# A change to a kernel

A Trainium2 kernel in raw Bass. Each change is traced through the code before it is run; then its result is given, and at the end why.

## The inputs

From the reference program:

~~~python
kernel_name = 'mk_prb_d1_jaxref_r4_950e2f'
_drawn_inputs = setup_inputs
def setup_inputs(seed: int=0):
    np.random.seed(seed)
    _w = jnp.asarray
    def _L0_attn_setup():
        import jax, jax.numpy as jnp
        import numpy as np
        B, S, E, H = (4, 512, 256, 16)
        HD = E // H
        key = jax.random.key(seed)
        ks = jax.random.split(key, 5)
        scale = 1.0 / np.sqrt(E)
        x = jax.random.normal(ks[0], (B, S, E), dtype=jnp.float32)
        Wqkv = jax.random.uniform(ks[1], (E, 3 * E), dtype=jnp.float32, minval=-scale, maxval=scale)
        bqkv = jax.random.uniform(ks[2], (3 * E,), dtype=jnp.float32, minval=-scale, maxval=scale)
        Wout = jax.random.uniform(ks[3], (E, E), dtype=jnp.float32, minval=-scale, maxval=scale)
        bout = jax.random.uniform(ks[4], (E,), dtype=jnp.float32, minval=-scale, maxval=scale)
        return {'x': x, 'Wqkv': Wqkv, 'bqkv': bqkv, 'Wout': Wout, 'bout': bout}
    _L0_attn_in = _L0_attn_setup()
    def _L0_ffn_setup():
        import jax, jax.numpy as jnp
        import numpy as np
        B, S, H, F, E = (4, 512, 256, 1024, 8)
        key = jax.random.key(seed)
        ks = jax.random.split(key, 8)
        s = 1.0 / np.sqrt(H)
        sf = 1.0 / np.sqrt(F)
        return {'x': jax.random.normal(ks[0], (B, S, H), jnp.float32), 'wr': jax.random.uniform(ks[1], (H, E), jnp.float32, -s, s), 'br': jax.random.uniform(ks[2], (E,), jnp.float32, -s, s), 'w1': jax.random.uniform(ks[3], (E, H, F), jnp.float32, -s, s), 'b1': jax.random.uniform(ks[4], (E, F), jnp.float32, -s, s), 'w2': jax.random.uniform(ks[5], (E, F, H), jnp.float32, -sf, sf), 'b2': jax.random.uniform(ks[6], (E, H), jnp.float32, -sf, sf)}
    _L0_ffn_in = _L0_ffn_setup()
    _d = {'L0_attn_x': _L0_attn_in['x'], 'L0_attn_Wqkv': _L0_attn_in['Wqkv'], 'L0_attn_bqkv': _L0_attn_in['bqkv'], 'L0_attn_Wout': _L0_attn_in['Wout'], 'L0_attn_bout': _L0_attn_in['bout'], 'L0_ffn_wr': _L0_ffn_in['wr'], 'L0_ffn_br': _L0_ffn_in['br'], 'L0_ffn_w1': _L0_ffn_in['w1'], 'L0_ffn_b1': _L0_ffn_in['b1'], 'L0_ffn_w2': _L0_ffn_in['w2'], 'L0_ffn_b2': _L0_ffn_in['b2']}
    _x0 = _d['L0_attn_x']
    _d['L0_attn_x'] = jax.random.normal(jax.random.fold_in(jax.random.key(seed), 1), (1, 4096, 256), dtype=_x0.dtype)
    del _x0
    return _d
def setup_inputs(seed=0):
    import zlib
    import numpy as np
    out = dict(_drawn_inputs(seed))
    spreads = {}
    factors = {'L0_attn_Wqkv': 6.394, 'L0_ffn_b1': 4.473, 'L0_ffn_b2': 3.143, 'L0_attn_bout': 3.301}
    for name, (base, spread) in spreads.items():
        noise = np.random.default_rng([zlib.crc32(name.encode()), seed]).standard_normal(out[name].shape)
        drawn = base * np.exp(spread * noise) if base else spread * noise
        out[name] = jnp.asarray(drawn.astype(out[name].dtype))
    for name, factor in factors.items():
        out[name] = (out[name] * factor).astype(out[name].dtype)
    return out
~~~

## The kernel

This version passes the check below. Parts that the changes do not touch are left out, as marked.

~~~python
import concourse.bass as bass
from concourse import mybir
from contextlib import ExitStack
F32 = mybir.dt.float32
BF16 = mybir.dt.bfloat16
I32 = mybir.dt.int32
ACT = mybir.ActivationFunctionType
ALU = mybir.AluOpType
X_AXIS = mybir.AxisListType.X
P = 128
S = 4096
E = 256
H = 16
D = E // H
KH = E // P
TILES = S // P
EPS = 1e-5
PARTS = 3
SPLIT_ROWS = 6 * D
SHIFT_ROWS = SPLIT_ROWS + PARTS
QB = 512
NQB = S // QB
UNITS = H * NQB
QT = QB // P
KT = S // P
KCHUNK = 1024
NKC = S // KCHUNK
CHUNKS = QT * NKC
ITEMS = CHUNKS + 1
BATCH = 8
NBATCH = KT // BATCH
PBUFS = 16
STBUFS = 3
VCOL = 32
KBUFS = 3
DMA = 16
QUERY_GROUPS = ((0, 3, 0), (3, 2, 1), (5, 1, 2))
KEY_GROUPS = ((0, 3, 0), (3, 2, 0), (5, 1, 0))
N_EXPERTS = 8
F = 1024
FT = F // P
RB = 256
RT = RB // P
BLOCKS = S // RB + N_EXPERTS - 1
SLOTS = BLOCKS * RB
COUNT_STEPS = S // RB
def wait(engine, sem, value):
    if not isinstance(value, int) or value > 0:
        engine.wait_ge(sem, value)
def wait_alone(engine, sem, value, turns):
    wait(engine, sem, value)
    engine.sem_inc(turns, 1)
def ring_base(step):
    return 0 if isinstance(step, int) and step == -2 else 33 + ITEMS * step
def build(nc, x, w_qk, w_vr, b_qk, b_vr, w_out, b_out, w1, b1, w2, b2,
          c_ident, c_identb, c_sel, c_before, c_ones, c_route, c_tokens, out):
    ctx = ExitStack()
    with ctx:
        def sb(name, shape, dtype=F32):
            return ctx.enter_context(nc.sbuf_tensor(name, shape, dtype))
        def sem(name):
            return ctx.enter_context(nc.semaphore(name))
        q_parts = nc.dram_tensor("q_parts", (H, PARTS, D, S), BF16).ap()
        k_parts = nc.dram_tensor("k_parts", (H, PARTS, D, S), BF16).ap()
        xn_rows = nc.dram_tensor("xn_rows", (S, E), F32).ap()
        slot_tokens = nc.dram_tensor("slot_tokens", (SLOTS, 1), I32).ap()
        y_rows = nc.dram_tensor("y_rows", (SLOTS, E), F32).ap()
        x_sb = sb("x_sb", [P, TILES, E])
# ... lines 69 to 88 left out
        before = sb("before", [P, P])
# ... lines 90 to 109 left out
        slot_tok = sb("slot_tok", [P, SLOTS // P], I32)
        gather_now = sb("gather_now", [P, 2, RT], I32)
        keys = sb("keys", [P, KBUFS * S], BF16)
        q_max = sb("q_max", [P, 2, QB], BF16)
        q_exp = sb("q_exp", [P, 2, QB], BF16)
        v_unit = sb("v_unit", [P, 2, KT, VCOL])
        pv_sb = sb("pv_sb", [P, QB])
        chunk_max = sb("chunk_max", [P, QT, NKC])
        neg_max = sb("neg_max", [P, 2, QT])
        rest = sb("rest", [P, 2, QT])
        max_parts = sb("max_parts", [P, PARTS * QT], BF16)
        max_rows = sb("max_rows", [PARTS * QT, 2, P], BF16)
        inv_sum = sb("inv_sum", [P, QT])
        wqk_sb = sb("wqk_sb", [P, KH, 2 * E])
        wvr_sb = sb("wvr_sb", [P, KH, E + N_EXPERTS])
        wout_sb = sb("wout_sb", [P, KH, E])
        bqk_sb = sb("bqk_sb", [P, 4])
        bvr_sb = sb("bvr_sb", [P, E + N_EXPERTS])
        bout_sb = sb("bout_sb", [P, E])
        ident = sb("ident", [P, P])
        identb = sb("identb", [P, P], BF16)
        sel = sb("sel", [P, D + 1])
        stats = sb("stats", [P, TILES, 6])
        mean_var = sb("mean_var", [P, TILES, 2])
        var_eps = sb("var_eps", [P, TILES])
        std = sb("std", [P, TILES])
        rstd = sb("rstd", [P, TILES])
        newton = sb("newton", [P, TILES])
        newton2 = sb("newton2", [P, TILES])
        qk_f32 = sb("qk_f32", [P, 2, 512])
        qk_rest = sb("qk_rest", [P, 2, 512])
        qk_stage = sb("qk_stage", [P, 2, PARTS, 512], BF16)
        scores = sb("scores", [P, KT, N_EXPERTS])
        oT = sb("oT", [P, 2, KH, P])
        ring = ctx.enter_context(nc.psum_tensor("ring", [P, 2, 2, 512], F32))
        st = ctx.enter_context(nc.psum_tensor("st", [P, STBUFS, 512], F32))
        pv = ctx.enter_context(nc.psum_tensor("pv", [P, 512], F32))
        def bank(n):
            return ring[:, n // 2, n % 2, :]
        x_loaded = [sem(f"x_loaded{c}") for c in range(4)]
        w_loaded = sem("w_loaded")
        vec = sem("vec")
        var_ready = sem("var_ready")
# ... lines 153 to 170 left out
        qe_loaded = [sem(f"qe_loaded{n}") for n in range(2)]
        ones_ready = sem("ones_ready")
        ring_full = sem("ring_full")
        ring_free = sem("ring_free")
        st_ready = sem("st_ready")
        exp_done = sem("exp_done")
        pv_done = sem("pv_done")
        pv_copied = sem("pv_copied")
        neg_ready = sem("neg_ready")
        pool_own = sem("pool_own")
        parts_ready = sem("parts_ready")
        inv_ready = sem("inv_ready")
        v_unit_ready = sem("v_unit_ready")
        bias_added = sem("bias_added")
        ot_ready = sem("ot_ready")
        ot_copied = sem("ot_copied")
        proj_ready = sem("proj_ready")
        proj_added = sem("proj_added")
        out_stored = sem("out_stored")
        xn_stored = sem("xn_stored")
        one_hot_ready = sem("one_hot_ready")
        ranks_ready = sem("ranks_ready")
        ranks_copied = sem("ranks_copied")
        slots_ready = sem("slots_ready")
        zeroed = sem("zeroed")
# ... lines 196 to 202 left out
        xgT_ready = sem("xgT_ready")
        xgT_copied = sem("xgT_copied")
        h_ready = sem("h_ready")
        gelu_done = sem("gelu_done")
        y_ready = sem("y_ready")
        y_copied = sem("y_copied")
        y_stored = [sem(f"y_stored{n}") for n in range(2)]
        y_back_ready = [sem(f"y_back_ready{c}") for c in range(4)]
        summed = sem("summed")
        xv = x.rearrange("(t p) e -> p t e", p=P)
        outv = out.rearrange("(t p) e -> p t e", p=P)
        CH = TILES // 4
        W_LOADS = 14
        W_BLOCK = 4 * DMA
        QK_LOADS = 3 * DMA
        QE_LOADS = 2 * QK_LOADS
        block = ctx.enter_context(nc.Block())
        @block.sync
        def _(sp):
            for c in range(4):
                sp.dma_start(x_sb[:, c * CH:(c + 1) * CH, :], xv[:, c * CH:(c + 1) * CH, :]).then_inc(x_loaded[c], 16)
            sp.dma_start(ident[:, :], c_ident).then_inc(w_loaded, 16)
            sp.dma_start(identb[:, :], c_identb).then_inc(w_loaded, 16)
            sp.dma_start(wvr_sb[:, :, :], w_vr.rearrange("(k p) n -> p k n", p=P)).then_inc(w_loaded, 16)
            sp.dma_start(bvr_sb[:, :], b_vr.partition_broadcast(P)).then_inc(w_loaded, 16)
            sp.dma_start(wqk_sb[:, :, :], w_qk.rearrange("(k p) n -> p k n", p=P)).then_inc(w_loaded, 16)
            sp.dma_start(bqk_sb[:, :], b_qk).then_inc(w_loaded, 16)
            sp.dma_start(sel[:, :], c_sel).then_inc(w_loaded, 16)
            sp.dma_start(wout_sb[:, :, :], w_out.rearrange("(k p) n -> p k n", p=P)).then_inc(w_loaded, 16)
            sp.dma_start(bout_sb[:, :], b_out.partition_broadcast(P)).then_inc(w_loaded, 16)
            sp.dma_start(before[:, :], c_before).then_inc(w_loaded, 16)
            sp.dma_start(ones[:, :], c_ones).then_inc(w_loaded, 16)
            sp.dma_start(route_c[:, :], c_route.partition_broadcast(P)).then_inc(w_loaded, 16)
            sp.dma_start(tokens[:, :], c_tokens).then_inc(w_loaded, 16)
            sp.dma_start(b1_all[:, :], b1).then_inc(w_loaded, 16)
            for c in range(4):
                sp.wait_ge(xn_ready, (c + 1) * CH)
                sp.dma_start(xn_rows.rearrange("(t p) e -> p t e", p=P)[:, c * CH:(c + 1) * CH, :],
                             xn[:, c * CH:(c + 1) * CH, :]).then_inc(xn_stored, 16)
            sp.wait_ge(zeroed, 1)
            sp.dma_start(slot_tokens.rearrange("(p c) o -> p (c o)", p=P), no_tokens[:, :]).then_inc(slots_zeroed, 16)
            def store_parts(nc_, mt):
                dst = (q_parts, q_parts, k_parts, k_parts)[mt]
                h0 = 8 * (mt % 2)
                wait_alone(sp, part3_ready, 4 * nc_ + mt + 1, sp_turns)
                for part in range(PARTS):
                    sp.dma_start(dst[h0:h0 + 8, part, :, bass.ds(nc_ * 512, 512)],
                                 qk_stage[:, mt % 2, part, :]).then_inc(stored[mt % 2], 16)
# ... lines 251 to 255 left out
            def load_keys(head, at, signal):
                for g, n, part in KEY_GROUPS:
                    sp.dma_start(keys[g * D:(g + n) * D, at:at + S],
                                 k_parts[head, part:part + n, :, :].rearrange("a d s -> (a d) s")).then_inc(signal, 16)
            def load_queries(unit, to, signal):
                src = q_parts[bass.ds((unit >> 3) & 15, 1), :, :, bass.ds((unit & 7) * QB, QB)]
                for g, n, part in QUERY_GROUPS:
                    one = src[:, part:part + 1, :, :].rearrange("h a d s -> (h a) d s")
                    sp.dma_start(to[g * D:(g + n) * D, :], one.to_broadcast([n, D, QB])).then_inc(signal, 16)
            load_keys(0, 0, k_first)
            load_queries(0, q_max[:, 0, :], qm_loaded[0])
            load_queries(1, q_max[:, 1, :], qm_loaded[1])
            load_keys(1, S, k_loaded)
            def step(i, t, keys_too=True, exp=True, ahead=True):
                s = 2 * i + t
                if keys_too:
                    wait_alone(sp, k_loaded, QK_LOADS + QK_LOADS * s, sp_turns)
                    wait_alone(sp, st_ready, KT * s, sp_turns)
                    eighth = (s & 7) * 512
                    slot = ((s >> 3) + 2) % KBUFS
                    for g, n, part in KEY_GROUPS:
                        sp.dma_start(keys[g * D:(g + n) * D, bass.ds(slot * S + eighth, 512)],
                                     k_parts[bass.ds(((s >> 3) + 2) & 15, 1), part:part + n, :, bass.ds(eighth, 512)]
                                     .rearrange("h a d s -> (h a d) s")).then_inc(k_loaded, 16)
                if exp:
                    wait_alone(sp, st_ready, KT * s, sp_turns)
                    load_queries(s + 1, q_exp[:, 1 - t, :], qe_loaded[1 - t])
                if ahead:
                    wait_alone(sp, ring_full, ring_base(s), sp_turns)
                    load_queries((s + 3) & 127, q_max[:, 1 - t, :], qm_loaded[1 - t])
                if exp:
                    at = CHUNKS // 2 if ahead or (isinstance(s, int) and s == -1) else 0
                    wait(sp, ring_free, ring_base(s) + at + 1)
                    for part in range(PARTS):
                        sp.dma_start(q_exp[SPLIT_ROWS + part:SPLIT_ROWS + part + 1, 1 - t, :]
                                     .rearrange("a (q c) -> a q c", q=QT),
                                     max_rows[part * QT:(part + 1) * QT, 1 - t, :]).then_inc(qe_loaded[1 - t], 16)
            wait(sp, ring_full, 16)
            load_queries(2, q_max[:, 0, :], qm_loaded[0])
# ... lines 295 to 301 left out
            sp.dma_start(slot_tok[:, :], slot_tokens.rearrange("(c p) o -> p (c o)", p=P),
                         allow_slow_non_contiguous=True).then_inc(slot_tok_loaded, 16)
            with sp.Fori(TILES + 2, 63) as i:
                step(i, 0)
# ... lines 306 to 309 left out
            def load_expert(b, t):
                e = sp.value_load(block_expert[0:1, bass.ds(b, 1)], min_val=0, max_val=N_EXPERTS - 1)
                sp.dma_start(w1_sb[:, t, :, :], w1[bass.ds(e, 1), :, :, :].rearrange("x p k f -> (x p) k f")).then_inc(w_ready[t], 16)
                sp.dma_start(w2_sb[:, t, :, :], w2[bass.ds(e, 1), :, :, :].rearrange("x p f e -> (x p) f e")).then_inc(w_ready[t], 16)
                sp.dma_start(b1_sb[:, t, :], b1_all[:, bass.ds(e * FT, FT)]).then_inc(w_ready[t], 16)
                sp.dma_start(b2_sb[:, t, :], b2[bass.ds(e, 1), :].rearrange("x e -> (x e)").partition_broadcast(P)).then_inc(w_ready[t], 16)
            def expert_step(b, t, load=True):
                wait_alone(sp, y_copied, b + 1, sp_turns)
                sp.dma_start(y_rows[bass.ds(b * RB, RB), :].rearrange("(r p) e -> p r e", p=P), y_sb[:, t, :, :]).then_inc(y_stored[t], 16)
                if load:
                    load_expert(b + 2, t)
# ... lines 321 to 334 left out
        def _(pe):
            pe.wait_ge(w_loaded, W_LOADS * 16)
            def value_tile(kt):
                wait(pe, tr_copied, kt // 2 + 1)
                wait(pe, v_copied, kt - 2)
                for k in range(KH):
                    last = nc.tensor.matmul(st[:, kt % STBUFS, 0:E + N_EXPERTS], xnT[:, k, kt * P:(kt + 1) * P],
                                            wvr_sb[:, k, :], start=(k == 0), stop=(k == KH - 1))
                last.then_inc(v_ready, 1)
            for n in range(TILES // 2):
                pe.wait_ge(xn_ready, 2 * n + 2)
                wait(pe, tr_copied, n - 3)
                for k in range(KH):
                    for u in range(2):
                        last = nc.tensor.transpose(bank(n % 4)[:, (2 * k + u) * P:(2 * k + u + 1) * P],
                                                   xn[:, 2 * n + u, k * P:(k + 1) * P], ident[:, :])
                last.then_inc(tr_ready, 1)
                if n:
                    value_tile(2 * n - 2)
# ... lines 354 to 356 left out
            def qk_item(c, mt):
                wait(pe, qk_copied, 4 * c + mt - 3)
                for k in range(KH):
                    last = nc.tensor.matmul(bank(mt), wqk_sb[:, k, mt * P:(mt + 1) * P],
                                            xnT[:, k, bass.ds(c * 512, 512)], start=(k == 0), stop=(k == KH - 1))
                last.then_inc(qk_ready, 1)
            for mt in range(4):
                qk_item(0, mt)
# ... lines 365 to 371 left out
            oh = one_hot[:, :, :].rearrange("p t e -> p (t e)")
            nc.tensor.matmul(pv[:, 0:KT * N_EXPERTS], before[:, :], oh, start=True, stop=True)
            nc.tensor.matmul(pv[:, KT * N_EXPERTS:], ones[:, :], oh, start=True, stop=True).then_inc(ranks_ready, 1)
            def max_chunk(s, t, c, n, par, key0):
                wait(pe, ring_free, n - 1)
                qt, kc = c // NKC, c % NKC
                for half in range(2):
                    last = nc.tensor.matmul(ring[:, par, half, :], q_max[0:SPLIT_ROWS, t, qt * P:(qt + 1) * P],
                                            keys[0:SPLIT_ROWS, bass.ds(key0 + kc * KCHUNK + half * 512, 512)],
                                            start=True, stop=True)
                last.then_inc(ring_full, 1)
            def aux(s, n, par, maxima, sums):
                wait(pe, ring_free, n - 1)
                if sums:
                    wait(pe, pv_copied, s)
                    for qt in range(QT):
                        last = nc.tensor.matmul(ring[:, par, 0, qt * VCOL:qt * VCOL + D + 1],
                                                pv_sb[:, qt * P:(qt + 1) * P], sel[:, :], start=True, stop=True)
                if maxima:
                    wait(pe, parts_ready, s + 2)
                    last = nc.tensor.transpose(ring[:, par, 1, :].bitcast(BF16)[0:PARTS * QT, 0:P],
                                               max_parts[:, :], identb[:, :])
                last.then_inc(ring_full, 1)
            def pv_batch(s, t, b):
                wait(pe, exp_done, KT * s + BATCH * (b + 1))
                if b == 0:
                    wait(pe, ranks_copied, 1)
                    wait(pe, pv_copied, s)
                    wait(pe, v_unit_ready, s + 1)
                for j in range(BATCH * b, BATCH * (b + 1)):
                    c = 32 * (j % 4)
                    last = nc.tensor.matmul(pv[c:c + VCOL, :], v_unit[:, t, j, :], probs[:, j % PBUFS, :],
                                            start=(j < 4), stop=(j >= KT - 4))
                last.then_inc(pv_done, 1)
            def step(i, t, maxima=True, exp=True, prev=True, aux_max=True, aux_sum=True, base=None):
                s = 2 * i + t
                base = ring_base(s) if base is None else base
                has_aux = aux_max or aux_sum
                if maxima:
                    wait(pe, qm_loaded[t], QK_LOADS * (i + 2))
                    wait(pe, k_first, QK_LOADS)
                    wait(pe, k_loaded, QK_LOADS if isinstance(s, int) and s < 2 else QK_LOADS * s)
                    max_keys = (((s + 2) >> 3) % KBUFS) * S
                if exp:
                    exp_keys = ((s >> 3) % KBUFS) * S
                    wait(pe, qe_loaded[t], QE_LOADS * (i + 1))
                k = 0
                first = (base % 2) if isinstance(base, int) else (1 + t) % 2
                for j in range(KT):
                    if exp:
                        if j == 0:
                            wait(pe, exp_done, KT * s - 1)
                        elif j == 1:
                            wait(pe, exp_done, KT * s)
                        elif j > 2:
                            wait(pe, exp_done, KT * s + j - 2)
                        nc.tensor.matmul(st[:, j % STBUFS, :], keys[0:SHIFT_ROWS, bass.ds(exp_keys + j * P, P)],
                                         q_exp[0:SHIFT_ROWS, t, :], start=True, stop=True).then_inc(st_ready, 1)
                    if j == 16 and has_aux:
                        aux(s, base + k, (first + k) % 2, aux_max, aux_sum)
                        k += 1
                    if maxima and j % 2 == 1:
                        max_chunk(s, t, j // 2, base + k, (first + k) % 2, max_keys)
                        k += 1
                    if j == 4 and prev:
                        pv_batch(s - 1, 1 - t, NBATCH - 1)
                    if j in (12, 20, 28) and exp:
                        pv_batch(s, t, (j - 12) // BATCH)
            step(-1, 0, exp=False, prev=False, aux_max=False, aux_sum=False)
            step(-1, 1, exp=False, prev=False, aux_sum=False)
            step(0, 0, prev=False, aux_sum=False)
            step(0, 1)
            with pe.Fori(1, 63) as i:
                step(i, 0)
                step(i, 1)
            END = ring_base(126)
            step(63, 0, maxima=False)
            step(63, 1, maxima=False, aux_max=False, base=END + 1)
            pv_batch(127, 1, NBATCH - 1)
            aux(128, END + 2, END % 2, False, True)
            def project(n):
                wait(pe, ot_copied, n + 1)
                wait(pe, proj_added, n - 1)
                for k in range(KH):
                    last = nc.tensor.matmul(bank(2 + n % 2)[:, 0:E], oT[:, n % 2, k, :], wout_sb[:, k, :],
                                            start=(k == 0), stop=(k == KH - 1))
                last.then_inc(proj_ready, 1)
            for n in range(TILES):
                wait(pe, ot_copied, n - 1)
                if n == 0:
                    pe.wait_ge(ring_free, END + 3)
                for k in range(KH):
                    last = nc.tensor.transpose(bank(n % 2)[:, k * P:(k + 1) * P], attn_out[:, n, k * P:(k + 1) * P], ident[:, :])
                last.then_inc(ot_ready, 1)
                if n:
                    project(n - 1)
            project(TILES - 1)
            def turn_block(b, t, i):
                wait(pe, gathered[t], RT * DMA * (i + 1))
                wait(pe, xgT_copied, b)
                for k in range(KH):
                    for r in range(RT):
                        last = nc.tensor.transpose(st[:, 0, (k * RT + r) * P:(k * RT + r + 1) * P],
                                                   xg[:, t, r, k * P:(k + 1) * P], ident[:, :])
                last.then_inc(xgT_ready, 1)
            def hidden(b, t, i):
                wait(pe, xgT_copied, b + 1)
                wait(pe, w_ready[t], W_BLOCK * (i + 1))
                for f in range(FT):
                    if f % 2 == 0:
                        wait(pe, gelu_done, (FT // 2) * (b - 1) + f // 2 + 1)
                    for k in range(KH):
                        last = nc.tensor.matmul(bank(f // 2)[:, (f % 2) * RB:(f % 2 + 1) * RB], w1_sb[:, t, k, f * P:(f + 1) * P],
                                                xgT[:, t, k, :], start=(k == 0), stop=(k == KH - 1))
                    if f % 2:
                        last.then_inc(h_ready, 1)
            def output(b, t):
                wait(pe, gelu_done, (FT // 2) * (b + 1))
                wait(pe, y_copied, b - 1)
                for r in range(RT):
                    for f in range(FT):
                        last = nc.tensor.matmul(st[:, 1 + t, r * E:(r + 1) * E], hT[:, t, f, r * P:(r + 1) * P],
                                                w2_sb[:, t, f, :], start=(f == 0), stop=(f == FT - 1))
                last.then_inc(y_ready, 1)
            def expert_step(i, t, ahead=True):
                b = 2 * i + t
                hidden(b, t, i)
                if ahead:
                    turn_block(b + 1, 1 - t, i + t)
                output(b, t)
# ... lines 502 to 510 left out
        def _(act):
            for c in range(4):
                act.wait_ge(var_ready, c + 1)
                nc.scalar.activation(std[:, c * CH:(c + 1) * CH], var_eps[:, c * CH:(c + 1) * CH], ACT.Sqrt).then_inc(std_ready, 1)
            for n in range(TILES // 2):
                act.wait_ge(tr_ready, n + 1)
                nc.scalar.activation(xnT[:, :, n * 2 * P:(n + 1) * 2 * P],
                                     bank(n % 4).rearrange("p (k s) -> p k s", k=KH), ACT.Copy).then_inc(tr_copied, 1)
            def qk_item(c, mt):
                n = 4 * c + mt
                wait(act, qk_ready, n + 1)
                wait(act, rest_ready, n - 1)
                nc.scalar.activation(qk_f32[:, mt % 2, :], bank(mt), ACT.Identity, bias=bqk_sb[:, mt:mt + 1]).then_inc(qk_f32_ready, 1)
                wait(act, stored[mt % 2], 16 * PARTS * (2 * c + mt // 2))
                nc.scalar.activation(qk_stage[:, mt % 2, 0, :], bank(mt), ACT.Identity, bias=bqk_sb[:, mt:mt + 1]).then_inc(qk_copied, 1)
            act.wait_ge(w_loaded, W_LOADS * 16)
            for mt in range(4):
                qk_item(0, mt)
            with act.Fori(1, S // 512) as c:
                for mt in range(4):
                    qk_item(c, mt)
            def copy_pv(s):
                wait(act, pv_done, NBATCH * s)
                if not (isinstance(s, int) and s < 2):
                    wait(act, ring_full, ring_base(s) - 8 if not (isinstance(s, int) and s > 126) else ring_base(126) + s - 126)
                nc.scalar.activation(pv_sb[:, :], pv[:, :], ACT.Copy).then_inc(pv_copied, 1)
            def step(i, t, prev=True):
                s = 2 * i + t
                for j in range(KT):
                    wait(act, st_ready, KT * s + j + 1)
                    wait(act, pv_done, NBATCH * s + j // BATCH - 1)
                    nc.scalar.activation(probs[:, j % PBUFS, :], st[:, j % STBUFS, :], ACT.Exp, scale=0.25).then_inc(exp_done, 1)
                    if j == 7 and prev:
                        copy_pv(s)
            step(0, 0, prev=False)
            step(0, 1)
            with act.Fori(1, 63) as i:
                step(i, 0)
                step(i, 1)
            step(63, 0)
            step(63, 1)
            copy_pv(128)
            for n in range(TILES):
                act.wait_ge(ot_ready, n + 1)
                wait(act, proj_ready, n - 1)
                nc.scalar.activation(oT[:, n % 2, :, :].rearrange("p k s -> p (k s)"), bank(n % 2)[:, 0:KH * P], ACT.Copy).then_inc(ot_copied, 1)
            def expert_step(i, t):
                b = 2 * i + t
                wait(act, w_ready[t], W_BLOCK * (i + 1))
                wait(act, y_ready, b - 1)
                for f in range(FT):
                    if f % 2 == 0:
                        wait(act, h_ready, (FT // 2) * b + f // 2 + 1)
                    ins = nc.scalar.activation(hT[:, t, f, :], bank(f // 2)[:, (f % 2) * RB:(f % 2 + 1) * RB],
                                               ACT.Gelu, bias=b1_sb[:, t, f:f + 1])
                    if f % 2:
                        ins.then_inc(gelu_done, 1)
            expert_step(0, 0)
            expert_step(0, 1)
            with act.Fori(1, BLOCKS // 2) as i:
                expert_step(i, 0)
                expert_step(i, 1)
            expert_step(BLOCKS // 2, 0)
        @block.vector
        def _(dve):
            count = [0]
            def chained(ins):
                count[0] += 1
                ins.then_inc(vec, 1)
                dve.wait_ge(vec, count[0])
            def normalise(c):
                lo, hi = c * CH, (c + 1) * CH
                dve.wait_ge(std_ready, c + 1)
                chained(nc.vector.reciprocal(rstd[:, lo:hi], std[:, lo:hi]))
                chained(nc.vector.tensor_tensor(newton[:, lo:hi], rstd[:, lo:hi], rstd[:, lo:hi], ALU.mult))
                chained(nc.vector.tensor_tensor(newton2[:, lo:hi], newton[:, lo:hi], var_eps[:, lo:hi], ALU.mult))
                chained(nc.vector.tensor_scalar(newton[:, lo:hi], newton2[:, lo:hi], -0.5, 1.5, ALU.mult, ALU.add))
                chained(nc.vector.tensor_tensor(std[:, lo:hi], rstd[:, lo:hi], newton[:, lo:hi], ALU.mult))
                for n in range(lo, hi):
                    nc.vector.tensor_scalar(xn[:, n, :], x_sb[:, n, :], mean_var[:, n, 0:1], std[:, n:n + 1],
                                            ALU.subtract, ALU.mult).then_inc(xn_ready, 1)
            for c in range(4):
                lo, hi = c * CH, (c + 1) * CH
# ... lines 594 to 603 left out
                dve.wait_ge(vec, count[0])
                nc.vector.tensor_scalar(var_eps[:, lo:hi], mean_var[:, lo:hi, 1], EPS, None, ALU.add).then_inc(var_ready, 1)
                if c:
                    normalise(c - 1)
            normalise(3)
            dve.wait_ge(w_loaded, W_LOADS * 16)
            for kt in range(TILES):
                dve.wait_ge(v_ready, kt + 1)
                b = st[:, kt % STBUFS, :]
                nc.vector.tensor_tensor(v_all[:, :, kt, :], b[:, 0:E].rearrange("p (h d) -> p h d", h=H),
                                        bvr_sb[:, 0:E].rearrange("p (h d) -> p h d", h=H), ALU.add)
                nc.vector.tensor_tensor(scores[:, kt, :], b[:, E:E + N_EXPERTS], bvr_sb[:, E:E + N_EXPERTS], ALU.add).then_inc(v_copied, 1)
            def over_experts(a):
                return a.unsqueeze(2).to_broadcast([P, a.shape[1], N_EXPERTS])
            def over_rows(a, n):
                return a.unsqueeze(1).to_broadcast([P, n, N_EXPERTS])
            dve.wait_ge(v_copied, TILES)
            chained(nc.vector.tensor_reduce(top[:, :], scores[:, :, :], axis=X_AXIS, op=ALU.max))
            chained(nc.vector.tensor_tensor(scan[:, 0, :, :], scores[:, :, :], over_experts(top[:, :]), ALU.is_equal))
            chained(nc.vector.tensor_tensor(scan[:, 1, :, :], scan[:, 0, :, :], over_rows(first_wins, KT), ALU.mult))
            chained(nc.vector.tensor_reduce(top[:, :], scan[:, 1, :, :], axis=X_AXIS, op=ALU.max))
            nc.vector.tensor_tensor(one_hot[:, :, :], over_rows(first_wins, KT), over_experts(top[:, :]), ALU.is_equal).then_inc(one_hot_ready, 1)
            def qk_item(c, mt):
                n = 4 * c + mt
                wait(dve, qk_f32_ready, n + 1)
                wait(dve, qk_copied, n + 1)
                wait(dve, part3_ready, n - 1)
                nc.vector.tensor_tensor(qk_rest[:, mt % 2, :], qk_f32[:, mt % 2, :], qk_stage[:, mt % 2, 0, :], ALU.subtract).then_inc(rest_ready, 1)
                wait(dve, rest_ready, n + 1)
                nc.vector.tensor_copy(qk_stage[:, mt % 2, 1, :], qk_rest[:, mt % 2, :]).then_inc(part2_ready, 1)
            for mt in range(4):
                qk_item(0, mt)
            with dve.Fori(1, S // 512) as c:
                for mt in range(4):
                    qk_item(c, mt)
            def max_chunk(c, n, par):
                wait(dve, ring_full, n + 1)
                nc.vector.tensor_reduce(chunk_max[:, c // NKC, c % NKC:c % NKC + 1], ring[:, par, :, :].rearrange("p a b -> p (a b)"),
                                        axis=X_AXIS, op=ALU.max).then_inc(ring_free, 1)
            def aux(s, t, n, par, maxima, sums):
                wait(dve, ring_full, n + 1)
                if maxima:
                    w = 1 - t
                    wait(dve, qe_loaded[w], QE_LOADS * ((s + 1) >> 1))
                    last = nc.vector.tensor_copy(max_rows[:, w, :], ring[:, par, 1, :].bitcast(BF16)[0:PARTS * QT, 0:P])
                if sums:
                    o = ring[:, par, 0, 0:QT * VCOL].rearrange("p (q v) -> p q v", q=QT)
                    wait(dve, ring_free, n)
                    nc.vector.reciprocal(inv_sum[:, :], o[:, :, D]).then_inc(inv_ready, 1)
                    wait(dve, inv_ready, s)
                    if isinstance(s, int) and s == 1:
                        dve.wait_ge(xn_stored, 4 * 16)
                    u = s - 1
                    last = nc.vector.tensor_tensor(attn_out[:, bass.ds((u & 7) * QT, QT), bass.ds(((u >> 3) & 15) * D, D)],
                                                   o[:, :, 0:D], inv_sum[:, :].unsqueeze(2).to_broadcast([P, QT, D]), ALU.mult)
                last.then_inc(ring_free, 1)
            def step(i, t, aux_max=True, aux_sum=True):
                s = 2 * i + t
                base = ring_base(s)
                first = (base % 2) if isinstance(base, int) else (1 + t) % 2
                k = 0
                wait(dve, neg_ready, s + 2)
                for c in range(CHUNKS):
                    if c == CHUNKS // 2 and (aux_max or aux_sum):
                        aux(s, t, base + k, (first + k) % 2, aux_max, aux_sum)
                        k += 1
                    max_chunk(c, base + k, (first + k) % 2)
                    k += 1
                wait(dve, ring_free, base + k)
                nc.vector.tensor_reduce(neg_max[:, t, :], chunk_max[:, :, :], axis=X_AXIS, op=ALU.max, negate=True).then_inc(neg_ready, 1)
            def route():
                rank, total = ranks[:, 0, :, :], ranks[:, 1, :, :]
                src = total
                for n, shift in enumerate((1, 2, 4, 8, 16)):
                    dst = scan[:, n % 2, :, :]
                    chained(nc.vector.tensor_copy(dst[:, 0:shift, :], src[:, 0:shift, :]))
                    chained(nc.vector.tensor_tensor(dst[:, shift:, :], src[:, shift:, :], src[:, 0:KT - shift, :], ALU.add))
                    src = dst
                counts = src[:, KT - 1, :]
                chained(nc.vector.tensor_tensor(over[:, :, :], counts.unsqueeze(2).to_broadcast([P, N_EXPERTS, COUNT_STEPS]), count_step, ALU.is_gt))
                chained(nc.vector.tensor_reduce(blocks[:, :], over[:, :, :], axis=X_AXIS, op=ALU.add))
                bsrc = blocks[:, :]
                for n, shift in enumerate((1, 2, 4)):
                    bdst = block_end[:, n % 2, :]
                    chained(nc.vector.tensor_copy(bdst[:, 0:shift], bsrc[:, 0:shift]))
                    chained(nc.vector.tensor_tensor(bdst[:, shift:], bsrc[:, shift:], bsrc[:, 0:N_EXPERTS - shift], ALU.add))
                    bsrc = bdst
                chained(nc.vector.tensor_tensor(block_cmp[:, :, :], over_experts(block_no), over_rows(bsrc, BLOCKS), ALU.is_ge))
# ... lines 692 to 713 left out
            END = ring_base(126)
# ... lines 715 to 718 left out
            for n in range(TILES):
                dve.wait_ge(proj_ready, n + 1)
                nc.vector.tensor_tensor(x_sb[:, n, :], bank(2 + n % 2)[:, 0:E], x_sb[:, n, :], ALU.add).then_inc(proj_added, 1)
            def turned(b, t):
                wait(dve, xgT_ready, b + 1)
                wait(dve, h_ready, (FT // 2) * (b - 1))
                nc.vector.tensor_copy(xgT[:, t, :, :].rearrange("p k r -> p (k r)"), st[:, 0, :]).then_inc(xgT_copied, 1)
            def expert_step(i, t, ahead=True):
                b = 2 * i + t
                if ahead:
                    turned(b + 1, 1 - t)
                wait(dve, y_stored[t], DMA * i)
                wait(dve, w_ready[t], W_BLOCK * (i + 1))
                wait(dve, y_ready, b + 1)
                nc.vector.tensor_tensor(y_sb[:, t, :, :], st[:, 1 + t, :].rearrange("p (r e) -> p r e", r=RT),
                                        b2_sb[:, t, :].unsqueeze(1).to_broadcast([P, RT, E]), ALU.add).then_inc(y_copied, 1)
            turned(0, 0)
            expert_step(0, 0)
# ... lines 737 to 741 left out
            for n in range(TILES):
                dve.wait_ge(y_back_ready[n // CH], 16 * CH)
                nc.vector.tensor_tensor(x_sb[:, n, :], x_sb[:, n, :], y_back[:, n, :], ALU.add).then_inc(summed, 1)
        @block.gpsimd
        def _(pool):
# ... lines 747 to 751 left out
            pool.wait_ge(ones_ready, 2)
            nc.gpsimd.memset(v_unit[:, :, :, D + 1:VCOL], 0.0).then_inc(ones_ready, 1)
            def qk_item(c, mt):
                n = 4 * c + mt
                wait(pool, part2_ready, n + 1)
                nc.gpsimd.tensor_tensor(qk_stage[:, mt % 2, 2, :], qk_rest[:, mt % 2, :], qk_stage[:, mt % 2, 1, :], ALU.subtract).then_inc(part3_ready, 1)
# ... lines 758 to 760 left out
            pool.wait_ge(xn_ready, TILES)
            pool.wait_ge(w_loaded, W_LOADS * 16)
            def values(u, to):
                wait_alone(pool, pv_done, NBATCH * (u - 1), pool_turns)
                nc.gpsimd.tensor_copy(v_unit[:, to, :, 0:D], v_all[:, bass.ds((u >> 3) & 15, 1), :, :].rearrange("p h k d -> p (h k) d")).then_inc(v_unit_ready, 1)
            def step(i, t):
                u = 2 * i + t + 1
                wait_alone(pool, neg_ready, u + 1, pool_turns)
                nm = neg_max[:, 1 - t, :]
                p = [max_parts[:, n * QT:(n + 1) * QT] for n in range(PARTS)]
                nc.gpsimd.tensor_copy(p[0], nm).then_inc(pool_own, 1)
                wait(pool, pool_own, 3 * u + 1)
                nc.gpsimd.tensor_tensor(rest[:, 0, :], nm, p[0], ALU.subtract).then_inc(pool_own, 1)
                wait_alone(pool, pool_own, 3 * u + 2, pool_turns)
                nc.gpsimd.tensor_copy(p[1], rest[:, 0, :]).then_inc(pool_own, 1)
                wait(pool, pool_own, 3 * u + 3)
                nc.gpsimd.tensor_tensor(p[2], rest[:, 0, :], p[1], ALU.subtract).then_inc(parts_ready, 1)
                values(u, 1 - t)
# ... lines 779 to 784 left out
            with pool.Fori(1, TILES + 1) as i:
# ... lines 786 to 793 left out
                tile_n = x_sb[:, bass.ds(i - 1, 1), :].rearrange("p n e -> p (n e)")
                nc.gpsimd.tensor_tensor(tile_n, tile_n, bout_sb[:, :], ALU.add).then_inc(bias_added, 1)
            with pool.Fori(TILES + 1, 63) as i:
                step(i, 0)
                step(i, 1)
            step(63, 0)
            def gather(i, t):
                b = 2 * i + t
                wait_alone(pool, xgT_ready, b - 1, pool_turns)
                wait_alone(pool, gathered[t], RT * DMA * i, pool_turns)
                nc.gpsimd.tensor_copy(gather_now[:, t, :], slot_tok[:, bass.ds(b * RT, RT)]).then_inc(gather_ready, 1)
                wait_alone(pool, gather_ready, b + 1, pool_turns)
                for r in range(RT):
                    nc.gpsimd.indirect_dma_start(out=xg[:, t, r, :], out_offset=None, in_=xn_rows,
                                                 in_offset=bass.IndirectOffsetOnAxis(ap=gather_now[:, t, r:r + 1], axis=0)).then_inc(gathered[t], 16)
            pool.wait_ge(slot_tok_loaded, 16)
            pool.wait_ge(pv_done, NBATCH * UNITS)
            gather(0, 0)
            gather(0, 1)
# ... lines 813 to 816 left out
            pool.wait_ge(y_stored[0], DMA * (BLOCKS // 2 + 1))
            pool.wait_ge(y_stored[1], DMA * (BLOCKS // 2))
            for n in range(TILES):
                nc.gpsimd.indirect_dma_start(out=y_back[:, n, :], out_offset=None, in_=y_rows,
                                             in_offset=bass.IndirectOffsetOnAxis(ap=slots[:, n:n + 1], axis=0)).then_inc(y_back_ready[n // CH], 16)
def kernel(**inputs):
    import numpy as np
    import concourse.bacc as bacc
    from concourse.bass_utils import run_bass_kernel_spmd
    a = {n: np.asarray(v) for n, v in inputs.items()}
    wqkv = a["L0_attn_Wqkv"].reshape(E, H, 3, D)
    bqkv = a["L0_attn_bqkv"].reshape(H, 3, D)
    sel = np.zeros((P, D + 1), np.float32)
    for p in range(P):
        if p % VCOL <= D:
            sel[p, p % VCOL] = 1
    import ml_dtypes
    arrays = {
        "x": a["L0_attn_x"].reshape(S, E),
        "w_qk": np.concatenate([wqkv[:, :, n, :].reshape(E, E) for n in (0, 1)], axis=1),
        "w_vr": np.concatenate([wqkv[:, :, 2, :].reshape(E, E), a["L0_ffn_wr"]], axis=1),
        "b_qk": np.ascontiguousarray(np.concatenate([bqkv[:, n, :].reshape(E) for n in (0, 1)]).reshape(4, P).T),
        "b_vr": np.concatenate([bqkv[:, 2, :].reshape(E), a["L0_ffn_br"]]),
        "w_out": a["L0_attn_Wout"],
        "b_out": a["L0_attn_bout"],
        "w1": a["L0_ffn_w1"].reshape(N_EXPERTS, KH, P, F).transpose(0, 2, 1, 3),
        "b1": a["L0_ffn_b1"].reshape(N_EXPERTS * FT, P).T,
        "w2": a["L0_ffn_w2"].reshape(N_EXPERTS, FT, P, E).transpose(0, 2, 1, 3),
        "b2": a["L0_ffn_b2"],
        "c_ident": np.eye(P, dtype=np.float32),
        "c_identb": np.eye(P, dtype=ml_dtypes.bfloat16),
        "c_sel": sel,
        "c_before": np.triu(np.ones((P, P), np.float32), 1),
        "c_ones": np.ones((P, P), np.float32),
        "c_route": np.concatenate([np.tile(RB * np.arange(COUNT_STEPS), N_EXPERTS), N_EXPERTS - np.arange(N_EXPERTS),
                                   np.arange(BLOCKS)]).astype(np.float32),
        "c_tokens": np.arange(S, dtype=np.int32).reshape(TILES, P).T,
    }
    arrays = {n: np.ascontiguousarray(v) for n, v in arrays.items()}
    nc = bacc.Bacc("TRN2", target_bir_lowering=False, num_devices=1)
    args = [nc.dram_tensor(n, v.shape, mybir.dt.from_np(v.dtype), kind="ExternalInput").ap() for n, v in arrays.items()]
    out = nc.dram_tensor("out", (S, E), F32, kind="ExternalOutput").ap()
    build(nc, *args, out)
    r = run_bass_kernel_spmd(nc, [arrays], core_ids=[0])
    return r.results[0]["out"].reshape(1, S, E)
~~~

## The check

Each version is built for the chip and then run in the instruction-level simulator with its race detector on. The run must end, and the outputs must be finite and agree with the reference within bounds. A version can fail by a data race, a semaphore race, a deadlock, NaN or inf, wrong values, a read of memory that it has not written, or a refusal by the build. The simulator fills memory that was never written with NaN and refuses most reads of bytes that still belong to an earlier tile.

## Change 1, to the kernel above

~~~diff
--- before.py
+++ after.py
@@ -27,8 +27,10 @@
 NKC = S // KCHUNK
 CHUNKS = QT * NKC
 ITEMS = CHUNKS + 1
-BATCH = 8
+BATCH = 4
 NBATCH = KT // BATCH
+PV_LAG = 4
+LATE = 1 + PV_LAG // BATCH
 PBUFS = 16
 STBUFS = 3
 VCOL = 32
@@ -53,7 +55,7 @@
 def ring_base(step):
     return 0 if isinstance(step, int) and step == -2 else 33 + ITEMS * step
 def build(nc, x, w_qk, w_vr, b_qk, b_vr, w_out, b_out, w1, b1, w2, b2,
-          c_ident, c_identb, c_sel, c_before, c_ones, c_route, c_tokens, out):
+          c_ident, c_identb, c_before, c_ones, c_route, c_tokens, out):
     ctx = ExitStack()
     with ctx:
         def sb(name, shape, dtype=F32):
@@ -119,6 +121,7 @@
         rest = sb("rest", [P, 2, QT])
         max_parts = sb("max_parts", [P, PARTS * QT], BF16)
         max_rows = sb("max_rows", [PARTS * QT, 2, P], BF16)
+        o_sum = sb("o_sum", [P, QT, D + 1])
         inv_sum = sb("inv_sum", [P, QT])
         wqk_sb = sb("wqk_sb", [P, KH, 2 * E])
         wvr_sb = sb("wvr_sb", [P, KH, E + N_EXPERTS])
@@ -128,7 +131,6 @@
         bout_sb = sb("bout_sb", [P, E])
         ident = sb("ident", [P, P])
         identb = sb("identb", [P, P], BF16)
-        sel = sb("sel", [P, D + 1])
         stats = sb("stats", [P, TILES, 6])
         mean_var = sb("mean_var", [P, TILES, 2])
         var_eps = sb("var_eps", [P, TILES])
@@ -180,6 +182,7 @@
         pool_own = sem("pool_own")
         parts_ready = sem("parts_ready")
         inv_ready = sem("inv_ready")
+        o_ready = sem("o_ready")
         v_unit_ready = sem("v_unit_ready")
         bias_added = sem("bias_added")
         ot_ready = sem("ot_ready")
@@ -212,7 +215,7 @@
         xv = x.rearrange("(t p) e -> p t e", p=P)
         outv = out.rearrange("(t p) e -> p t e", p=P)
         CH = TILES // 4
-        W_LOADS = 14
+        W_LOADS = 13
         W_BLOCK = 4 * DMA
         QK_LOADS = 3 * DMA
         QE_LOADS = 2 * QK_LOADS
@@ -227,7 +230,6 @@
             sp.dma_start(bvr_sb[:, :], b_vr.partition_broadcast(P)).then_inc(w_loaded, 16)
             sp.dma_start(wqk_sb[:, :, :], w_qk.rearrange("(k p) n -> p k n", p=P)).then_inc(w_loaded, 16)
             sp.dma_start(bqk_sb[:, :], b_qk).then_inc(w_loaded, 16)
-            sp.dma_start(sel[:, :], c_sel).then_inc(w_loaded, 16)
             sp.dma_start(wout_sb[:, :, :], w_out.rearrange("(k p) n -> p k n", p=P)).then_inc(w_loaded, 16)
             sp.dma_start(bout_sb[:, :], b_out.partition_broadcast(P)).then_inc(w_loaded, 16)
             sp.dma_start(before[:, :], c_before).then_inc(w_loaded, 16)
@@ -385,8 +387,8 @@
                 if sums:
                     wait(pe, pv_copied, s)
                     for qt in range(QT):
-                        last = nc.tensor.matmul(ring[:, par, 0, qt * VCOL:qt * VCOL + D + 1],
-                                                pv_sb[:, qt * P:(qt + 1) * P], sel[:, :], start=True, stop=True)
+                        last = nc.tensor.transpose(ring[:, par, 0, qt * P:(qt + 1) * P],
+                                                   pv_sb[:, qt * P:(qt + 1) * P], ident[:, :])
                 if maxima:
                     wait(pe, parts_ready, s + 2)
                     last = nc.tensor.transpose(ring[:, par, 1, :].bitcast(BF16)[0:PARTS * QT, 0:P],
@@ -433,10 +435,12 @@
                     if maxima and j % 2 == 1:
                         max_chunk(s, t, j // 2, base + k, (first + k) % 2, max_keys)
                         k += 1
-                    if j == 4 and prev:
-                        pv_batch(s - 1, 1 - t, NBATCH - 1)
-                    if j in (12, 20, 28) and exp:
-                        pv_batch(s, t, (j - 12) // BATCH)
+                    if j % BATCH == PV_LAG % BATCH:
+                        b = (j - PV_LAG) // BATCH - 1
+                        if b >= 0 and exp:
+                            pv_batch(s, t, b)
+                        if b < 0 and prev:
+                            pv_batch(s - 1, 1 - t, NBATCH + b)
             step(-1, 0, exp=False, prev=False, aux_max=False, aux_sum=False)
             step(-1, 1, exp=False, prev=False, aux_sum=False)
             step(0, 0, prev=False, aux_sum=False)
@@ -447,7 +451,8 @@
             END = ring_base(126)
             step(63, 0, maxima=False)
             step(63, 1, maxima=False, aux_max=False, base=END + 1)
-            pv_batch(127, 1, NBATCH - 1)
+            for b in range(NBATCH - LATE, NBATCH):
+                pv_batch(127, 1, b)
             aux(128, END + 2, END % 2, False, True)
             def project(n):
                 wait(pe, ot_copied, n + 1)
@@ -538,9 +543,9 @@
                 s = 2 * i + t
                 for j in range(KT):
                     wait(act, st_ready, KT * s + j + 1)
-                    wait(act, pv_done, NBATCH * s + j // BATCH - 1)
+                    wait(act, pv_done, NBATCH * s + j // BATCH + 1 - PBUFS // BATCH)
                     nc.scalar.activation(probs[:, j % PBUFS, :], st[:, j % STBUFS, :], ACT.Exp, scale=0.25).then_inc(exp_done, 1)
-                    if j == 7 and prev:
+                    if j == PV_LAG + 1 and prev:
                         copy_pv(s)
             step(0, 0, prev=False)
             step(0, 1)
@@ -647,15 +652,17 @@
                     wait(dve, qe_loaded[w], QE_LOADS * ((s + 1) >> 1))
                     last = nc.vector.tensor_copy(max_rows[:, w, :], ring[:, par, 1, :].bitcast(BF16)[0:PARTS * QT, 0:P])
                 if sums:
-                    o = ring[:, par, 0, 0:QT * VCOL].rearrange("p (q v) -> p q v", q=QT)
+                    o = ring[:, par, 0, :].rearrange("p (q g v) -> p q v g", q=QT, g=P // VCOL)[:, :, 0:D + 1, :]
                     wait(dve, ring_free, n)
-                    nc.vector.reciprocal(inv_sum[:, :], o[:, :, D]).then_inc(inv_ready, 1)
+                    nc.vector.tensor_reduce(o_sum[:, :, :], o, axis=X_AXIS, op=ALU.add).then_inc(o_ready, 1)
+                    wait(dve, o_ready, s)
+                    nc.vector.reciprocal(inv_sum[:, :], o_sum[:, :, D]).then_inc(inv_ready, 1)
                     wait(dve, inv_ready, s)
                     if isinstance(s, int) and s == 1:
                         dve.wait_ge(xn_stored, 4 * 16)
                     u = s - 1
                     last = nc.vector.tensor_tensor(attn_out[:, bass.ds((u & 7) * QT, QT), bass.ds(((u >> 3) & 15) * D, D)],
-                                                   o[:, :, 0:D], inv_sum[:, :].unsqueeze(2).to_broadcast([P, QT, D]), ALU.mult)
+                                                   o_sum[:, :, 0:D], inv_sum[:, :].unsqueeze(2).to_broadcast([P, QT, D]), ALU.mult)
                 last.then_inc(ring_free, 1)
             def step(i, t, aux_max=True, aux_sum=True):
                 s = 2 * i + t
@@ -826,10 +833,6 @@
     a = {n: np.asarray(v) for n, v in inputs.items()}
     wqkv = a["L0_attn_Wqkv"].reshape(E, H, 3, D)
     bqkv = a["L0_attn_bqkv"].reshape(H, 3, D)
-    sel = np.zeros((P, D + 1), np.float32)
-    for p in range(P):
-        if p % VCOL <= D:
-            sel[p, p % VCOL] = 1
     import ml_dtypes
     arrays = {
         "x": a["L0_attn_x"].reshape(S, E),
@@ -845,7 +848,6 @@
         "b2": a["L0_ffn_b2"],
         "c_ident": np.eye(P, dtype=np.float32),
         "c_identb": np.eye(P, dtype=ml_dtypes.bfloat16),
-        "c_sel": sel,
         "c_before": np.triu(np.ones((P, P), np.float32), 1),
         "c_ones": np.ones((P, P), np.float32),
         "c_route": np.concatenate([np.tile(RB * np.arange(COUNT_STEPS), N_EXPERTS), N_EXPERTS - np.arange(N_EXPERTS),
~~~

### Trace

1. The hunks, in order.
   - Constants: `BATCH` 8→4, so `NBATCH` 4→8. `PV_LAG = 4` and `LATE = 2` are new.
   - `c_sel` leaves the signature. `o_sum` [P,4,17] fp32 is added and `sel` removed. Semaphore `o_ready` is added. `W_LOADS` goes 14→13 and the `sel` DMA goes.
   - PE `aux`: four matmuls against `sel` become four transposes of `pv_sb` into `ring[:, par, 0, :]`.
   - PE `step`: new places for `pv_batch`, and a tail of two batches.
   - ACT: a new `pv_done` threshold, and `copy_pv` moves from j=7 to j=5.
   - DVE `aux`: reduce into `o_sum`, wait on `o_ready`, reciprocal, then multiply from `o_sum`.
   - Host: the `sel` array and its entry go.

2. Arguments and load count. The remaining increments of `w_loaded` are ident, identb, wvr, bvr, wqk, bqk, wout, bout, before, ones, route_c, tokens and b1_all: 13, and 13*16 = 208 is the new threshold. `arrays` now runs c_ident, c_identb, c_before, c_ones, c_route, c_tokens, which matches the signature. The two printed uses of `sel` (its load and the matmul) are both gone.

3. Does every batch run exactly once, in order? In `step`, `j % 4 == 0` triggers.
   - j=0 gives b=-2, that is batch 6 of s-1; j=4 gives b=-1, batch 7 of s-1.
   - j=8, 12, 16, 20, 24, 28 give batches 0 to 5 of s.
   - Steps at -1 have `exp=False, prev=False` and run none. Step 0 skips the two late ones. Step 1 runs 6 and 7 of step 0 with `v_unit` half 1-t = 0, which is right.
   - After step 127, `range(6, 8)` runs 6 and 7.
   That is 8 increments per unit and 1024 in all, matching `NBATCH * UNITS`.

4. Accumulation flags. Batch 0 covers j=0..3 at partitions 0, 32, 64, 96, all with `start`. Batch 7 covers j=28..31 with `stop`. Each quadrant gets one start per unit. The Trainium skill's PSUM page says the bits are cleared per bank and written quadrant, so the four interleaved groups stay independent. The split into batches does not change the sums.

5. Are `probs` slots overwritten early? Exp j of step s reuses the slot of j-16, in batch j//4-4, whose completion makes `pv_done` 8s + j//4 - 3. The code waits for `NBATCH * s + j // BATCH + 1 - 4`, the same number. At s=1: j=0 waits 5 (batch 4 of step 0, j=16..19), j=8 waits 7, j=12 waits 8, j=16 waits 9. At s=127, j=31 waits 1020, batch 3 of 127, which holds j=12..15. Exact.

6. Can PE and ACT wait on each other? Batch b of s is issued at PE j=4b+8 and waits for `exp_done` 32s+4b+4; PE at that j has already waited for 32s+4b+6. Batch 6 at j=0 waits for 32s-4, already covered by 32s-1. Batch 7 at j=4 waits for 32s, covered too. ACT's exp j needs batch j//4-4, issued at PE trip 4*(j//4)-8, ahead of score matmul j. For j<8 that trip lies in the previous step (j=0: trip 24). No cycle forms.

7. `copy_pv(s)` at ACT j=5. It waits for `pv_done` 8s, batch 7 of s-1, queued at PE j=4 before the score matmul of j=5. It also waits for `ring_full` at 33+17s-8 = ring_base(s-1)+9, the count just after `aux(s-1)`, the ninth item; so the old `pv_sb` has been read. Copies 127 and 128 wait for END+1 and END+2, the aux items of steps 126 and 127. Batch 0 of s, now at j=8, waits for `pv_copied` s, which comes after exp j=5. Exp j=5 needs only scores PE issued before j=8. The earlier place holds.

8. `v_unit`. `values(u)` overwrites the half last used by unit u-2 after `pv_done` 8*(u-1), all eight of its batches. Batch 0 of s waits for `v_unit_ready` s+1, produced by `values(s)`, whose own threshold 8*(s-1) is reached from PE step s-1, j=4. PE at j=8 of step s can therefore be released. The `aux(s)` wait on `parts_ready` s+2 needs pool step u=s+1, behind `values(s)` but ahead of `values(s+1)`; nothing circular.

9. The transposes. Input fp32 [128,128] from SBUF, identity fp32, output fp32 [128,128] at qt*128: four fill 512 columns, one 2 KiB bank. The maxima transpose goes to `ring[:, par, 1, :]`, another bank. `wait(pe, ring_free, n - 1)` frees both banks of `par`. All 128 rows of `pv_sb` now reach PSUM: is any row undefined? `v_unit` columns 17..31 are memset to 0, and each batch writes all 32 rows of its quadrant. Who sets column 16 lies in lines left out (747 to 751), but the old path read it too and the diff does not alter its writer.

10. The reduction. Row index r = 32g+v becomes the transposed column. `"p (q g v) -> p q v g"` with q=4, g=4 leaves v=32; the slice gives [128,4,17,4] with steps 128, 1, 32. Reducing the innermost gives [128,4,17], the shape of `o_sum`, each entry the sum over the four quadrants. That is what `sel` did with ones at p%32. PSUM reads by VectorE are legal, and this instruction has one tensor input. The multiply has two SBUF inputs, both starting at partition 0.

11. DVE ordering. RAW on `o_sum`: `o_ready` is incremented once per sums call, first at s=1, and the wait is for s. The reciprocal then reads it; `inv_ready` s precedes the multiply. WAR on `o_sum`: the previous multiply incremented `ring_free` and `wait(dve, ring_free, n)` stands before the reduce, covering it and the preceding max chunk. Could PE refill the ring bank too soon? The final `ring_free` increment comes from the multiply, after the reduce's completion was awaited. The `max_rows` copy carries no increment of its own, but it precedes the reduce on a strict FIFO queue. Its SP reader waits for `ring_free`, raised only after the reduce, reciprocal and multiply. `xn_stored` still guards the first `attn_out` write.

12. End of attention. The last sums call (s=128) gives `o_ready` 128. The DVE calls are in lines left out, with an unchanged signature and the same numbering as `inv_ready`. `ring_free` END+3 still gates `bank(0)`.

13. Space: `o_sum` is 272 bytes against 68 removed for `sel`. The total cannot be formed, since many buffers are left out; the growth is 204 bytes per partition before any padding. One more semaphore is small against the 256 on the core, of which some are reserved.

14. Weighing. No fault was met in the count of batches, slot reuse, ordering or values. The riskiest new access is the DVE read of the transposed bank with the write of `o_sum`, closed by `wait(dve, ring_full, n + 1)`, `wait(dve, ring_free, n)` and `wait(dve, o_ready, s)`. Left over are the unseen space total and the builder's view of the three-free-dim reduce. The forecast is a pass.

Verdict before the run: it passes the check (chance of passing: 88 in 100).

### Result

The version passed the check.

## Why change 1 passed

A near version deadlocked:

~~~text
DeadlockException: Deadlock detected!
simulate(): machine quiescent with 10 timeline(s) still parked — deadlock:
  Core 0: PE waits for ACT, ACT waits for PE.
  The program has branches, so an instruction said to be still to come may never run.
  Core 0: PE is stuck at I-1467 (EventSemaphore, just before kernel.py:405): pv_copied (Sem135) is 0 and must be >= 1. ACT I-3602 (Activation, kernel.py:541) would add 1, but comes 2 instructions after I-3599, where ACT is stuck; 5 more instructions would add to it.
[cut]
~~~

From that version to this one:

~~~diff
--- before.py
+++ after.py
@@ -30,6 +30,6 @@
 BATCH = 4
 NBATCH = KT // BATCH
-PV_LAG = 2
-LATE = 1 + (PV_LAG - 1) // BATCH
+PV_LAG = 4
+LATE = 1 + PV_LAG // BATCH
 PBUFS = 16
 STBUFS = 3
@@ -546,5 +546,5 @@
                     wait(act, pv_done, NBATCH * s + j // BATCH + 1 - PBUFS // BATCH)
                     nc.scalar.activation(probs[:, j % PBUFS, :], st[:, j % STBUFS, :], ACT.Exp, scale=0.25).then_inc(exp_done, 1)
-                    if j == 7 and prev:
+                    if j == PV_LAG + 1 and prev:
                         copy_pv(s)
             step(0, 0, prev=False)
~~~

The weak place is a circle between PE and ACT over `pv`. Batch 0 of a step waits for `pv_copied` s; `copy_pv(s)` sits in ACT's stream behind exps that need scores PE issues later.

Here `PV_LAG = 4` makes `j % BATCH == PV_LAG % BATCH` put batch 7 of the previous step at PE j=4 and batch 0 at j=8. ACT copies after exp j=5. That exp needs the score of j=5, and the copy needs batch 7; PE issues both before j=8, so PE's wait can be met. `wait(pe, pv_copied, s)` still protects `pv` from the new `start` matmuls.

In the near version `PV_LAG = 2` put batch 0 at PE j=6, while `if j == 7 and prev:` kept the copy behind exp j=7. Its score is issued by PE after batch 0. At s=1 PE therefore stops with `pv_copied` at 0, needing 1, and the message names that wait and the ACT copy that would raise it. ACT's own stop is likely the `st_ready` wait for j=7; the message does not print that semaphore.

The deciding rule comes from the code and the message: each engine's stream is in order, so the copy may depend only on PE work placed before batch 0. By the printed lines, `PV_LAG = 4` with the copy at j=7 would also clear this circle; not run.

On a chip. No chip run of this version is shown, and a pass in the simulator leaves that open.

The trace in hindsight. The forecast was right. Step 7 decided it, with step 6: batch 0 at PE j=8, the copy after exp j=5, batch 7 at j=4, and the scores ACT needs issued before j=8. The recounts hold: 13 loads, 1024 batches, `pv_done` thresholds 5, 7, 8, 9 and 1020, 204 bytes of growth. Step 9 rested on left-out lines for column 16 of `v_unit`, step 12 for the last sums calls. The result settles the doubts left in step 14, the space total and the builder's acceptance of the reduce.

To carry over. When a change moves a consumer batch earlier in one engine's loop, find the other engine's instruction its wait needs, and check that everything ahead of that instruction depends only on work the first engine issues before the batch.
